# Expert stage: transposing the gathered rows' low half by DMA, a four-slot xT, and the h copy moved from ScalarE to VectorE

A Trainium2 kernel in raw Bass, reviewed for correctness before it was run.

## The reference

~~~python
import numpy as np
import jax
import jax.numpy as jnp
def _softmax(x, axis=-1):
    return jax.nn.softmax(x, axis=axis)
def _gelu(x):
    return jax.nn.gelu(x, approximate=True)
def _silu(x):
    return jax.nn.silu(x)
def _sigmoid(x):
    return jax.nn.sigmoid(x)
def _layernorm(x, axis=-1, eps=1e-05):
    m = jnp.mean(x, axis=axis, keepdims=True)
    v = jnp.var(x, axis=axis, keepdims=True)
    return (x - m) / jnp.sqrt(v + eps)
def _scatter_add(tgt, idx, src, axis=0):
    return tgt.at[idx].add(src)
def _segment_sum(src, seg, n):
    return jax.ops.segment_sum(src, seg, n)
kernel_name = 'mk_xattn_ffn_d2_seqx_r4_5405a5'
def setup_inputs(seed: int=0):
    np.random.seed(seed)
    _w = jnp.asarray
    def _rec_inputs():
        import jax
        import jax.numpy as jnp
        _rk = jax.random.key(seed)
        x = -0.0002928 + 1 * jax.random.normal(jax.random.fold_in(_rk, 1), (16, 100, 512), jnp.float32)
        _lenS = 100 - jax.random.randint(jax.random.fold_in(_rk, 7), (16,), 0, max(1, 100 // 4) + 1, jnp.int32)
        _lenS2 = 361 - jax.random.randint(jax.random.fold_in(_rk, 8), (16,), 0, max(1, 361 // 4) + 1, jnp.int32)
        _ctx_512P = jax.random.normal(jax.random.fold_in(_rk, 11), (16, 16, 128), jnp.float32)
        _ctx_512c = jax.random.dirichlet(jax.random.fold_in(_rk, 511), 0.3 * jnp.ones((16,), jnp.float32), (16, 361))
        _ctx_512t = jnp.einsum('bsk,bkd->bsd', _ctx_512c, _ctx_512P)
        _ctx_512t = _ctx_512t * jax.lax.rsqrt(jnp.mean(jnp.square(_ctx_512t)) + 1e-12) * 0.953939
        ctx_512 = 0.000227908 + 0.99994 * (_ctx_512t + 0.3 * jax.random.normal(jax.random.fold_in(_rk, 611), (16, 361, 128), jnp.float32))
        return (x, ctx_512)
    x, ctx_512 = _rec_inputs()
    def _L0_xattn_setup():
        import jax, jax.numpy as jnp
        import numpy as np
        B, S, L = (2, 256, 256)
        DIM_Q, H, K, D_C, D_CQ, R = (512, 16, 128, 128, 384, 64)
        def _rope_tables(seq_len, dim, dtype):
            inv_freq = 1.0 / 10000.0 ** (jnp.arange(0, dim, 2, dtype=dtype) / dim)
            t = jnp.arange(seq_len, dtype=dtype)
            freqs = t[:, None] * inv_freq[None, :]
            sin = jnp.repeat(jnp.sin(freqs), 2, axis=-1)
            cos = jnp.repeat(jnp.cos(freqs), 2, axis=-1)
            return (sin, cos)
        def _rotate_half(x):
            h = x.shape[-1] // 2
            return jnp.concatenate([-x[..., h:], x[..., :h]], axis=-1)
        key = jax.random.key(seed)
        ks = jax.random.split(key, 8)
        s_in = 1.0 / np.sqrt(DIM_Q)
        s_k = 1.0 / np.sqrt(K)
        s_cq = 1.0 / np.sqrt(D_CQ)
        s_c = 1.0 / np.sqrt(D_C)
        return {'hidden_q': jax.random.normal(ks[0], (B, S, DIM_Q), jnp.float32), 'kv_c': jax.random.normal(ks[1], (B, L, D_C), jnp.float32), 'Wq': jax.random.normal(ks[2], (H * K, DIM_Q), jnp.float32) * s_in, 'w_kc_q': jax.random.normal(ks[3], (H, K, D_CQ), jnp.float32) * s_k, 'w_kc_kv': jax.random.normal(ks[4], (H, K, D_C), jnp.float32) * s_k, 'W_qr': jax.random.normal(ks[5], (H, D_CQ, R), jnp.float32) * s_cq / np.sqrt(R), 'W_kr': jax.random.normal(ks[6], (H, D_C, R), jnp.float32) * s_c, 'Wo': jax.random.normal(ks[7], (DIM_Q, H * K), jnp.float32) * s_k}
    _L0_xattn_all = _L0_xattn_setup()
    _L0_xattn_in = {k: v for k, v in _L0_xattn_all.items() if k in ('Wq', 'w_kc_q', 'w_kc_kv', 'W_qr', 'W_kr', 'Wo')}
    del _L0_xattn_all
    def _L0_ffn_setup():
        import jax, jax.numpy as jnp
        import numpy as np
        GROUP_SIZE = 64
        def ternary_quant(w_fp32, g=GROUP_SIZE):
            w = w_fp32.astype(jnp.bfloat16)
            w_g = w.reshape(-1, g)
            scale = jnp.clip(jnp.mean(jnp.abs(w_g), axis=-1, keepdims=True), 1e-08, None)
            q = jnp.clip(jnp.round(w_g / scale), -1, 1)
            w_hat = (q * scale).reshape(w.shape)
            return w + jax.lax.stop_gradient(w_hat - w)
        def rms_norm(x):
            eps = jnp.finfo(x.dtype).eps.astype(jnp.float32)
            xf = x.astype(jnp.float32)
            inv = jax.lax.rsqrt(jnp.mean(xf * xf, axis=-1, keepdims=True) + eps)
            return (xf * inv).astype(x.dtype)
        key = jax.random.key(seed)
        k1, k2, k3 = jax.random.split(key, 3)
        B, S, D = (2, 512, 512)
        H = 4 * D
        x = jax.random.normal(k1, (B, S, D), dtype=jnp.float32).astype(jnp.bfloat16)
        w_gate_up = jax.random.normal(k2, (2 * H, D), dtype=jnp.float32) * 0.02
        w_proj = jax.random.normal(k3, (D, H), dtype=jnp.float32) * 0.02
        return {'x': x, 'w_gate_up': w_gate_up, 'w_proj': w_proj}
    _L0_ffn_all = _L0_ffn_setup()
    _L0_ffn_in = {k: v for k, v in _L0_ffn_all.items() if k in ('w_gate_up', 'w_proj')}
    del _L0_ffn_all
    def _L1_xattn_setup():
        import jax, jax.numpy as jnp
        import numpy as np
        B, S, H, NH, L = (2, 512, 512, 16, 128)
        HD = H // NH
        key = jax.random.key(seed)
        k1, k2, k3, k4, k5 = jax.random.split(key, 5)
        scale = 0.02
        return {'q': jax.random.normal(k1, (B, S, H), dtype=jnp.float32), 'latent_kv': jax.random.normal(k2, (B, S, L), dtype=jnp.float32), 'Wq': jax.random.normal(k3, (H, H), dtype=jnp.float32) * scale, 'Wkv_expand': jax.random.normal(k4, (2 * H, L), dtype=jnp.float32) * scale, 'Wout': jax.random.normal(k5, (H, H), dtype=jnp.float32) * scale}
    _L1_xattn_all = _L1_xattn_setup()
    _L1_xattn_in = {k: v for k, v in _L1_xattn_all.items() if k in ('Wq', 'Wkv_expand', 'Wout')}
    del _L1_xattn_all
    def _L1_ffn_setup():
        import jax
        import jax.numpy as jnp
        import numpy as np
        NUM_EXPERTS = 32
        HIDDEN = 512
        INTER = 192
        TOP_K = 8
        TAU = 0.05
        BATCH, SEQ = (2, 256)
        key = jax.random.key(seed)
        k1, k2, k3, k4 = jax.random.split(key, 4)
        return {'hidden_states': jax.random.normal(k1, (BATCH, SEQ, HIDDEN), dtype=jnp.float32), 'gate_weight': jax.random.normal(k2, (NUM_EXPERTS, HIDDEN), dtype=jnp.float32) * 0.02, 'gate_up_proj': jax.random.normal(k3, (NUM_EXPERTS, 2 * INTER, HIDDEN), dtype=jnp.float32) * 0.02, 'down_proj': jax.random.normal(k4, (NUM_EXPERTS, HIDDEN, INTER), dtype=jnp.float32) * 0.02, 'layer_alpha': jnp.array(1.0, dtype=jnp.float32)}
    _L1_ffn_all = _L1_ffn_setup()
    _L1_ffn_in = {k: v for k, v in _L1_ffn_all.items() if k in ('gate_weight', 'gate_up_proj', 'down_proj', 'layer_alpha')}
    del _L1_ffn_all
    return {'x': x, 'ctx_512': ctx_512, 'L0_xattn_Wq': _L0_xattn_in['Wq'], 'L0_xattn_w_kc_q': _L0_xattn_in['w_kc_q'], 'L0_xattn_w_kc_kv': _L0_xattn_in['w_kc_kv'], 'L0_xattn_W_qr': _L0_xattn_in['W_qr'], 'L0_xattn_W_kr': _L0_xattn_in['W_kr'], 'L0_xattn_Wo': _L0_xattn_in['Wo'], 'L0_ffn_w_gate_up': _L0_ffn_in['w_gate_up'], 'L0_ffn_w_proj': _L0_ffn_in['w_proj'], 'L1_xattn_Wq': _L1_xattn_in['Wq'], 'L1_xattn_Wkv_expand': _L1_xattn_in['Wkv_expand'], 'L1_xattn_Wout': _L1_xattn_in['Wout'], 'L1_ffn_gate_weight': _L1_ffn_in['gate_weight'], 'L1_ffn_gate_up_proj': _L1_ffn_in['gate_up_proj'], 'L1_ffn_down_proj': _L1_ffn_in['down_proj'], 'L1_ffn_layer_alpha': _L1_ffn_in['layer_alpha']}
def reference(x, ctx_512, L0_xattn_Wq, L0_xattn_w_kc_q, L0_xattn_w_kc_kv, L0_xattn_W_qr, L0_xattn_W_kr, L0_xattn_Wo, L0_ffn_w_gate_up, L0_ffn_w_proj, L1_xattn_Wq, L1_xattn_Wkv_expand, L1_xattn_Wout, L1_ffn_gate_weight, L1_ffn_gate_up_proj, L1_ffn_down_proj, L1_ffn_layer_alpha):
    import jax
    import jax.numpy as jnp
    def _L0_xattn_ref(hidden_q, kv_c, Wq, w_kc_q, w_kc_kv, W_qr, W_kr, Wo):
        import jax, jax.numpy as jnp
        import numpy as np
        B, S, L = (2, 256, 256)
        DIM_Q, H, K, D_C, D_CQ, R = (512, 16, 128, 128, 384, 64)
        def _rope_tables(seq_len, dim, dtype):
            inv_freq = 1.0 / 10000.0 ** (jnp.arange(0, dim, 2, dtype=dtype) / dim)
            t = jnp.arange(seq_len, dtype=dtype)
            freqs = t[:, None] * inv_freq[None, :]
            sin = jnp.repeat(jnp.sin(freqs), 2, axis=-1)
            cos = jnp.repeat(jnp.cos(freqs), 2, axis=-1)
            return (sin, cos)
        def _rotate_half(x):
            h = x.shape[-1] // 2
            return jnp.concatenate([-x[..., h:], x[..., :h]], axis=-1)
        b, s, _ = hidden_q.shape
        l = kv_c.shape[1]
        q_hk = (hidden_q @ Wq.T).reshape(b, s, H, K)
        q_big = jnp.einsum('bshk,hkq->bshq', q_hk, w_kc_q)
        sin, cos = _rope_tables(l, D_C, kv_c.dtype)
        kv_rope = kv_c * cos[None] + _rotate_half(kv_c) * sin[None]
        q_r = jnp.einsum('bshq,hqr->bhsr', q_big, W_qr)
        k_r = jnp.einsum('bld,hdr->bhlr', kv_rope, W_kr)
        scores = jnp.einsum('bhsr,bhlr->bhsl', q_r, k_r)
        attn = jax.nn.softmax(scores, axis=-1)
        ctx_c = jnp.einsum('bhsl,bld->bhsd', attn, kv_rope)
        ctx_lat = jnp.einsum('bhsd,hkd->bshk', ctx_c, w_kc_kv)
        out = ctx_lat.reshape(b, s, H * K) @ Wo.T
        return out
    def _L0_ffn_ref(x, w_gate_up, w_proj):
        import jax, jax.numpy as jnp
        import numpy as np
        GROUP_SIZE = 64
        def ternary_quant(w_fp32, g=GROUP_SIZE):
            w = w_fp32.astype(jnp.bfloat16)
            w_g = w.reshape(-1, g)
            scale = jnp.clip(jnp.mean(jnp.abs(w_g), axis=-1, keepdims=True), 1e-08, None)
            q = jnp.clip(jnp.round(w_g / scale), -1, 1)
            w_hat = (q * scale).reshape(w.shape)
            return w + jax.lax.stop_gradient(w_hat - w)
        def rms_norm(x):
            eps = jnp.finfo(x.dtype).eps.astype(jnp.float32)
            xf = x.astype(jnp.float32)
            inv = jax.lax.rsqrt(jnp.mean(xf * xf, axis=-1, keepdims=True) + eps)
            return (xf * inv).astype(x.dtype)
        wq_gu = ternary_quant(w_gate_up)
        gu = jnp.einsum('bsd,hd->bsh', x, wq_gu)
        gate, up = jnp.split(gu, 2, axis=-1)
        h = jax.nn.silu(gate) * up
        hn = rms_norm(h)
        wq_p = ternary_quant(w_proj)
        return jnp.einsum('bsh,dh->bsd', hn, wq_p)
    def _L1_xattn_ref(q, latent_kv, Wq, Wkv_expand, Wout):
        import jax, jax.numpy as jnp
        import numpy as np
        B, S, H, NH, L = (2, 512, 512, 16, 128)
        HD = H // NH
        b, sq, _ = q.shape
        sk = latent_kv.shape[1]
        qp = q @ Wq.T
        kv = latent_kv @ Wkv_expand.T
        k, v = jnp.split(kv, 2, axis=-1)
        qh = qp.reshape(b, sq, NH, HD).transpose(0, 2, 1, 3)
        kh = k.reshape(b, sk, NH, HD).transpose(0, 2, 1, 3)
        vh = v.reshape(b, sk, NH, HD).transpose(0, 2, 1, 3)
        inv_sqrt_d = 1.0 / jnp.sqrt(jnp.float32(HD))
        scores = jnp.einsum('bhqd,bhkd->bhqk', qh, kh) * inv_sqrt_d
        causal = jnp.tril(jnp.ones((sq, sk), dtype=bool))
        scores = jnp.where(causal, scores, jnp.finfo(scores.dtype).min)
        attn = jax.nn.softmax(scores, axis=-1)
        out = jnp.einsum('bhqk,bhkd->bhqd', attn, vh)
        out = out.transpose(0, 2, 1, 3).reshape(b, sq, H)
        return out @ Wout.T
    def _L1_ffn_ref(hidden_states, gate_weight, gate_up_proj, down_proj, layer_alpha):
        import jax
        import jax.numpy as jnp
        import numpy as np
        NUM_EXPERTS = 32
        HIDDEN = 512
        INTER = 192
        TOP_K = 8
        TAU = 0.05
        BATCH, SEQ = (2, 256)
        B, S, H = hidden_states.shape
        x = hidden_states.reshape(-1, H)
        T = x.shape[0]
        logits = x @ gate_weight.T
        probs = jax.nn.softmax(logits.astype(jnp.float32), axis=-1).astype(logits.dtype)
        topv, topi = jax.lax.top_k(probs, TOP_K)
        topv = topv / jnp.clip(topv.sum(axis=-1, keepdims=True), 1e-12)
        scaled = topv * layer_alpha.astype(topv.dtype)
        active = scaled >= TAU
        empty = ~jnp.any(active, axis=-1)
        fallback = jnp.arange(TOP_K)[None, :] == jnp.argmax(scaled, axis=-1)[:, None]
        active = active | empty[:, None] & fallback
        routing_weights = topv * active.astype(topv.dtype)
        routing_weights = routing_weights / jnp.clip(routing_weights.sum(axis=-1, keepdims=True), 1e-12)
        combine = jnp.zeros((T, NUM_EXPERTS), dtype=x.dtype)
        combine = combine.at[jnp.arange(T)[:, None], topi].add(routing_weights)
        def expert_step(acc, xs):
            w_gu, w_d, c_e = xs
            gu = x @ w_gu.T
            g, u = jnp.split(gu, 2, axis=-1)
            h = jax.nn.silu(g) * u
            acc = acc + h @ w_d.T * c_e[:, None]
            return (acc, None)
        out, _ = jax.lax.scan(expert_step, jnp.zeros_like(x), (gate_up_proj, down_proj, combine.T))
        return out.reshape(B, S, H)
    x = x + _L0_xattn_ref(_layernorm(x, axis=-1), ctx_512, L0_xattn_Wq, L0_xattn_w_kc_q, L0_xattn_w_kc_kv, L0_xattn_W_qr, L0_xattn_W_kr, L0_xattn_Wo)
    x = x + _L0_ffn_ref(_layernorm(x, axis=-1), L0_ffn_w_gate_up, L0_ffn_w_proj)
    x = x + _L1_xattn_ref(_layernorm(x, axis=-1), ctx_512, L1_xattn_Wq, L1_xattn_Wkv_expand, L1_xattn_Wout)
    x = x + _L1_ffn_ref(_layernorm(x, axis=-1), L1_ffn_gate_weight, L1_ffn_gate_up_proj, L1_ffn_down_proj, L1_ffn_layer_alpha)
    return x
_drawn_inputs = setup_inputs
def setup_inputs(seed=0):
    import zlib
    import numpy as np
    out = dict(_drawn_inputs(seed))
    spreads = {}
    factors = {'L1_xattn_Wq': 8.0,
     'L1_ffn_gate_weight': 8.0,
     'L1_ffn_gate_up_proj': 8.0,
     'L1_ffn_down_proj': 8.0}
    for name, (base, spread) in spreads.items():
        noise = np.random.default_rng([zlib.crc32(name.encode()), seed]).standard_normal(out[name].shape)
        drawn = base * np.exp(spread * noise) if base else spread * noise
        out[name] = jnp.asarray(drawn.astype(out[name].dtype))
    for name, factor in factors.items():
        out[name] = (out[name] * factor).astype(out[name].dtype)
    return out
~~~

## The kernel before

This version passed the check below.

Parts that the change does not touch are left out, as marked.

~~~python
from contextlib import ExitStack
import numpy as np
import concourse.bass as bass
from concourse import mybir
ALU = mybir.AluOpType
ACT = mybir.ActivationFunctionType
AX = mybir.AxisListType.X
F32 = mybir.dt.float32
F16 = mybir.dt.float16
BF16 = mybir.dt.bfloat16
P = 128
BATCH, SEQ, DIM = 16, 100, 512
TOK = BATCH * SEQ
KT = DIM // P
CB = 4
CH = CB * SEQ
NCH = BATCH // CB
KEYS, DC = 361, 128
KEYT = [128, 128, KEYS - 256]
HEADS, HK, DCQ, RD = 16, 128, 384, 64
GROUPS = HEADS // 4
ROWS = HEADS * SEQ
FIRST_TILE = (0, 4, 7, 10, -(-ROWS // P))
HID = 4 * DIM
HT = HID // P
QG = 64
HD = DIM // HEADS
NEXP, INTER, TOPK, TAU = 32, 192, 8, 0.05
PAIRS = NEXP // 2
LN_EPS = 1e-5
RMS_EPS = float(np.finfo(np.float32).eps)
MASKED = -1e30
# ... lines 33 to 49 left out
class Core:
# ... lines 51 to 53 left out
    def sem(self, name):
        handle = self.sems.enter_context(self.nc.semaphore(name))
# ... lines 56 to 66 left out
    def sb(self, ctx, name, shape, dt):
        return ctx.enter_context(self.nc.sbuf_tensor(name, shape, dt))
    def banks(self, ctx, name, n, dt=F32):
        return [ctx.enter_context(self.nc.psum_tensor(f"{name}{i}", [P, 512], dt)) for i in range(n)]
def constants(core, pool):
    nc, made = core.nc, core.made
    n = [0]
    def alone(ins):
        n[0] += 1
        ins.then_inc(made, 1)
        pool.wait_ge(made, n[0])
    def identity():
        alone(nc.gpsimd.memset(core.ident[:, :], 0.0))
# ... lines 80 to 96 left out
IDENT_MADE = 2
C_SCALE, KR_SCALE, N_SCALE = 256.0, 16.0, 16.0
QR_DOWN = 16.0
QP_DOWN = C_SCALE / QR_DOWN * KR_SCALE
class LayerNorm:
# ... lines 102 to 176 left out
    def high(self, act, b, p, use=None):
        act.wait_ge(self.turned.sem, self.turned.after(b if use is None else use))
        self.core.nc.scalar.activation(self.cols(self.core.hT_hi, b), self.sums(p), ACT.Copy).then_inc(self.hi.sem, 1)
    def low(self, dve, b, p, use=None):
        dve.wait_ge(self.hi.sem, self.hi.after(b if use is None else use))
        self.core.nc.vector.tensor_tensor(self.cols(self.core.hT_lo, b), self.sums(p), self.cols(self.core.hT_hi, b),
# ... lines 183 to 193 left out
def prepare(core, w):
# ... lines 195 to 197 left out
    DQT = DCQ // P
    NH, NK = 4, 4
# ... lines 200 to 211 left out
    with ExitStack() as ctx:
# ... lines 213 to 237 left out
        with nc.Block() as block:
# ... lines 239 to 279 left out
            @block.gpsimd
            def _(pool):
                identity, columns, others = constants(core, pool)
                identity()
                prod.start(pool)
                pool.wait_ge(tab_in, 32)
                half = DC // 2
                for i in range(BATCH // 2):
                    for p in range(2):
                        b = i * 2 + p
                        k = b % NK
                        pool.wait_ge(kv_in[k].sem, kv_in[k].after(b // NK))
                        nc.gpsimd.tensor_tensor(a[:, p], kv[:, k], cos[:, :, :], ALU.mult).then_inc(prod.sem, 1)
                        nc.gpsimd.tensor_tensor(s[:, p, :, 0:half], kv[:, k, :, half:DC], sin[:, :, 0:half],
                                                ALU.mult).then_inc(prod.sem, 1)
                        nc.gpsimd.tensor_tensor(s[:, p, :, half:DC], kv[:, k, :, 0:half], sin[:, :, half:DC],
                                                ALU.mult).then_inc(prod.sem, 1)
                        pool.wait_ge(prod.sem, prod.after(b))
                        pool.wait_ge(turned.sem, turned.room(b))
                        pool.wait_ge(lo.sem, lo.room(b))
                        nc.gpsimd.tensor_tensor(r[:, p], a[:, p], s[:, p], ALU.add).then_inc(roped.sem, 1)
                        pool.wait_ge(roped.sem, roped.after(b))
                        if b < BATCH // 2:
                            columns(b * NEXP * 2 // BATCH, (b + 1) * NEXP * 2 // BATCH)
# ... lines 304 to 349 left out
            def _(act):
# ... lines 351 to 355 left out
                def context_hi(i, b, p):
                    act.wait_ge(saved[p].sem, saved[p].room(i))
                    act.wait_ge(roped.sem, roped.after(b))
                    nc.scalar.activation(parts[:, p, 0], r[:, p], ACT.Copy).then_inc(hi.sem, 1)
                    act.wait_ge(turned.sem, turned.after(b))
                    nc.scalar.activation(lat_parts[:, p, 0, :], lat_cols(p), ACT.Copy).then_inc(hi.sem, 1)
                    nc.scalar.activation(parts[:, p, 2], key_cols(p), ACT.Copy).then_inc(hi.sem, 1)
                def inner_hi(h, p):
                    act.wait_ge(g_sum.sem, g_sum.after(h))
# ... lines 365 to 444 left out
UNITS = KT * 2 * HID // DIM + HT
QS_MIN = 1e-8
Q_SPLIT = 257.0 / 512.0
W2 = 16.0
GU = 6 * P
XCOLS = DIM + NEXP
TINY = 1e-12
class Ternary:
    D = 3
# ... lines 454 to 510 left out
def attention0(core, w_ternary, ln_next):
    nc = core.nc
    x, hT_hi, hT_lo = core.x_rows, core.hT_hi, core.hT_lo
    HP = HEADS // 2
    STEPS = CB * GROUPS
    LAST = NCH - 1
    D = Ternary.D
    UNITS_OF = ((2, 3), (4, 5), (6,), (7, 8), (9, 10), (11,)), ((2,), (3, 4), (5,), (6, 7), (8,), (9, 10), (11,))
    HALF = 3 * HEADS // 2
# ... lines 520 to 531 left out
    with ExitStack() as ctx:
# ... lines 533 to 544 left out
        sbank = ctx.enter_context(nc.psum_tensor("s_banks", [P, 4, 512], F32))
# ... lines 546 to 570 left out
        with nc.Block() as block:
# ... lines 572 to 852 left out
            @block.gpsimd
            def _(pool):
                def normalise(c, s):
                    pool.wait_ge(inverse.sem, inverse.after(c * STEPS + s))
                    n = len(tiles_of(s % GROUPS))
                    nc.gpsimd.tensor_tensor(pr[:, s % 3, 0:n], pr[:, s % 3, 0:n],
# ... lines 859 to 967 left out
SPLIT_COLS = 768
SPLIT_PARTS = 6
SPLITS = PAIRS * SPLIT_PARTS // NCH
class ExpertSplit:
    D = 4
# ... lines 973 to 1053 left out
H_SCALE = 16.0
NORM_AT, TURN_AT, LOW_AT = (5, 7, 9, 11), (7, 9, 11, 13), (8, 10, 12, 14)
FIRST_AT = (13, 14)
STEP_SPLITS = [range(t + (t > 4), t + (t > 4) + 1 + (t in (4, HT - 1))) for t in range(HT)]
LATE_SPLITS = [range(HT + 2 + 2 * m, HT + 4 + 2 * m) for m in range(KT - 1)] + [()]
def ffn0(core, t):
# ... lines 1060 to 1069 left out
    core.split_gu = nc.dram_tensor("split_gu", [PAIRS, P, KT, 2 * 2 * 2 * INTER], F16, kind="Internal").ap()
    core.split_d = nc.dram_tensor("split_d", [PAIRS, P, 2, 3 * DIM], F16, kind="Internal").ap()
    with ExitStack() as ctx:
# ... lines 1073 to 1080 left out
        ln = LayerNorm(core, ctx, "ln2", CB, banks=1)
        g_ps = core.banks(ctx, "gate_ps", 2)
        u_ps = core.banks(ctx, "up_ps", 2)
        d_ps = core.banks(ctx, "down_ps", 2)
# ... lines 1085 to 1092 left out
        with nc.Block() as block:
# ... lines 1094 to 1117 left out
            def _(pe):
                def up(c, t):
# ... lines 1120 to 1123 left out
                    if c and t == 0:
                        pe.wait_ge(ln.lo.sem, ln.lo.after(first(c, CB - 1)))
                    for ps, mt in ((g_ps[t % 2], t), (u_ps[t % 2], HT + t)):
                        for k in range(KT):
                            for a in (core.hT_hi, core.hT_lo):
                                last = nc.tensor.matmul(ps[:, 0:CH], weights(mt, k), a[:, k, bass.ds(c * CH, CH)],
                                                        start=(k == 0 and a is core.hT_hi),
                                                        stop=(k == KT - 1 and a is core.hT_lo))
                    last.then_inc(gu.sem, 1)
                def squares(c):
                    pe.wait_ge(summed.sem, summed.after(c * HT + HT - 1))
# ... lines 1135 to 1138 left out
                    last.then_inc(sq_turned.sem, 1)
                def down(c, m):
                    pe.wait_ge(core.down_in, 16)
                    pe.wait_ge(d_copied.sem, d_copied.room(c * KT + m))
# ... lines 1143 to 1159 left out
                def chunk(c, before):
# ... lines 1161 to 1169 left out
                    for m in range(KT):
                        down(c, m)
                        if c + 1 < NCH and m < CB - 1:
                            ln.turn(pe, first(c + 1, m + 1), (m + 1) % 2)
# ... lines 1174 to 1182 left out
            def _(act):
# ... lines 1184 to 1186 left out
                def gate(c, t):
                    n = c * HT + t
                    act.wait_ge(gu.sem, gu.after(n))
                    act.wait_ge(made.sem, made.room(n))
                    nc.scalar.activation(sg[:, t % 2, :], g_ps[t % 2][:, 0:CH], ACT.Silu).then_inc(gated.sem, 1)
                def high(c, t):
                    act.wait_ge(made.sem, made.after(c * HT + t))
# ... lines 1194 to 1232 left out
            def _(dve):
# ... lines 1234 to 1238 left out
                es.lo_done.start(dve)
                def product(c, t):
                    n = c * HT + t
                    dve.wait_ge(gated.sem, gated.after(n))
# ... lines 1243 to 1245 left out
                    nc.vector.scalar_tensor_tensor(hf[:, t % 2, :], sg[:, t % 2, :], H_SCALE, u_ps[t % 2][:, 0:CH],
                                                   ALU.mult, ALU.mult).then_inc(made.sem, 1)
                def low(c, t):
                    dve.wait_ge(act_hi.sem, act_hi.after(c * HT + t))
                    nc.vector.tensor_tensor(hh[:, 1, t, :], hf[:, t % 2, :], hh[:, 0, t, :], ALU.subtract
# ... lines 1251 to 1287 left out
                def first_low(c, j):
                    ln.low(dve, c * CB + j, j % 2, first(c, j))
                def chunk(c, before):
                    for t in range(HT + 1):
                        if before and t == 1:
                            add_rows(c - 1, KT - 1)
                        if before and t in LOW_AT:
                            b = LOW_AT.index(t)
                            ln.low(dve, (c - 1) * CB + b, b % 2, second(c - 1, b))
                        if t < HT:
                            product(c, t)
                        if t >= 1:
                            low(c, t - 1)
                            for j in STEP_SPLITS[t - 1]:
                                es.lo(dve, c, j)
# ... lines 1303 to 1351 left out
K_UP = 16.0
QK = 2 * KT
HQ = HEADS // KT
OWN = HQ - 1
LAG = 2
LAST = BATCH + LAG + 4
NORM2_FROM = 2
HB = 4
LOWEST = -1e38
# ... lines 1361 to 1393 left out
def attention1(core, ln_all):
# ... lines 1395 to 1409 left out
    row_hi, row_lo = Steps(core, "row_hi"), Steps(core, "row_lo")
    row_saved = Slots(core, "row_saved", 2, per=16)
    logits, chain, softened = core.sem("logits"), core.sem("choice"), core.sem("gate_exp")
    top, cut = core.sem("gate_top"), core.sem("gate_cut")
    core.xtab = nc.dram_tensor("xtab", [TOK, XCOLS], F32, kind="Internal").ap()
    core.acc = [nc.dram_tensor(f"acc{k}", [TOK, DIM], F32, kind="Internal").ap() for k in range(NACC)]
# ... lines 1416 to 1422 left out
    with ExitStack() as ctx:
# ... lines 1424 to 1457 left out
        sbank = ctx.enter_context(nc.psum_tensor("s1_banks", [P, HQ, 512], F32))
# ... lines 1459 to 1473 left out
        with nc.Block() as block:
            @block.sync
            def _(sp):
# ... lines 1477 to 1479 left out
                full = TOK // P * P
                for a in range(1, NACC):
                    sp.dma_start(core.acc[a][0:full, :].rearrange("(r p) d -> p r d", p=P),
                                 zero[:, 0:DIM].unsqueeze(1).to_broadcast([P, TOK // P, DIM])).then_inc(acc_set, 16)
                    sp.dma_start(core.acc[a][full:TOK, :], zero[0:TOK - full, 0:DIM]).then_inc(acc_set, 16)
                for k in range(NCH):
# ... lines 1486 to 1489 left out
                    for b in range(k * CB, (k + 1) * CB):
                        sp.wait_ge(row_lo.sem, row_lo.after(b))
                        sp.dma_start(core.xtab[b * SEQ:(b + 1) * SEQ, 0:DIM],
                                     row[:, b % 2].rearrange("p h d -> p (h d)").bitcast(F32)
                                     ).then_inc(row_saved[b % 2].sem, 16)
                sp.wait_ge(acc_set, 16 * (2 * (NACC - 1) + NCH))
                for p in range(2):
                    sp.wait_ge(row_saved[p].sem, row_saved[p].after(BATCH // 2 - 1))
# ... lines 1498 to 1747 left out
            @block.gpsimd
            def _(pool):
                nc.gpsimd.memset(zero[:, :], 0.0).then_inc(cleared, 1)
                def normalise(b):
                    pool.wait_ge(inverse.sem, inverse.after(b))
                    nc.gpsimd.tensor_tensor(pr[:, b % 3], pr[:, b % 3],
                                            sm[:, b % 3, 3, :].unsqueeze(2).to_broadcast([SEQ, HEADS, SEQ]),
                                            ALU.mult).then_inc(weighed.sem, 1)
                def row_low(b):
                    pool.wait_ge(row_hi.sem, row_hi.after(b))
                    nc.gpsimd.tensor_tensor(row[:, b % 2, 1, :], h[:, b % HB, :], row[:, b % 2, 0, :], ALU.subtract
                                            ).then_inc(row_lo.sem, 1)
# ... lines 1760 to 1939 left out
                            ln.before_root(dve, k)
                    for k, j in norms_at(s):
                        norm_low(k * CB + j)
                        norm_low(k * CB + j + 1)
                choose()
SCORE_SCALE = float(HD) ** -0.5 / K_UP
NB = 4
GU_COLS = KT * 2 * INTER
RING = 2 * GU_COLS + 5 * DIM
TILES = (TOK * TOPK - NEXP) // P + NEXP
GROUP = 4
TABLE = -(-TILES // GROUP) * GROUP
SPARE = 10
FAR = 32768.0
ROUND = 1.5 * 2.0 ** 23
NX, NACC, NO = 8, 2, 6
class ExpertWeights:
    def __init__(self, core, ctx):
        self.core, self.nc = core, core.nc
        self.ring = core.sb(ctx, "ring", [P, NB * RING], F16)
        self.w_in = Slots(core, "expert_in", NB, per=96)
    def load(self, sp, e):
        core, q, x, r = self.core, e // 2, e % 2, e % NB * RING
        d, h = r + 2 * GU_COLS, P // 2
        sem = self.w_in[e % NB].sem
        main, tail = core.split_d[q][:, :, x * DIM:(x + 1) * DIM], core.split_d[q][x * h:(x + 1) * h, :, 2 * DIM:3 * DIM]
        def pair(rows, col, n):
            return self.ring[rows, d + col * DIM:d + (col + n) * DIM]
        sp.dma_start(self.ring[:, r:d].rearrange("p (k n) -> p k n", k=KT),
                     core.split_gu[q].rearrange("p k (e n) -> p k e n", e=2)[:, :, x, :]).then_inc(sem, 16)
        sp.dma_start(pair(slice(0, P), 0, 2).rearrange("p (h n) -> p h n", h=2), main).then_inc(sem, 16)
# ... lines 1971 to 1974 left out
def route(core, t, ew, ln):
    nc = core.nc
    NU = BATCH * TOPK
    OH = 4
# ... lines 1979 to 1994 left out
    core.sources = core.sb(core.whole, "slot_sources", [P, TABLE], mybir.dt.int32)
    core.xg = core.sb(core.whole, "xg", [P, NX, XCOLS], F32)
    core.tile_tab = core.sb(core.whole, "tile_tab", [1, TABLE // GROUP, 3, GROUP], mybir.dt.int32)
    core.end_tab = core.sb(core.whole, "end_tab", [1, NEXP], mybir.dt.int32)
    core.put_tab = core.sb(core.whole, "put_tab", [1, NO], mybir.dt.int32)
    core.ident_h = core.sb(core.whole, "ident_h", [P, P], F16)
    with ExitStack() as ctx:
# ... lines 2002 to 2007 left out
        tiles = core.sb(ctx, "tile_rows", [1, 3, TABLE], F32)
        puts = core.sb(ctx, "put_counts", [1, NO], F32)
        sel = core.sb(ctx, "slot_sel", [SEQ, BATCH, NEXP], F32)
        cnt = core.sb(ctx, "tile_counts", [NEXP, 2, P], F32)
# ... lines 2012 to 2038 left out
        with nc.Block() as block:
# ... lines 2040 to 2075 left out
            def _(act):
                nc.scalar.activation(core.ident_h[:, :], core.ident[:, :], ACT.Copy)
                nc.scalar.activation(core.xg[:, :, :].rearrange("p n c -> p (n c)"),
                                     core.ones[:, 0:1].to_broadcast([P, NX * XCOLS]), ACT.Copy, scale=0.0)
                for n in range(NB):
                    d = n * RING + 2 * GU_COLS + 3 * DIM
# ... lines 2082 to 2092 left out
            @block.gpsimd
            def _(pool):
                n = [0]
                def const(ins):
# ... lines 2097 to 2099 left out
                const(nc.gpsimd.tensor_copy(tri[:, 0, :], core.unseen[0:NEXP, 0, 0:NEXP]))
                pool.wait_ge(consts, n[0])
                const(nc.gpsimd.tensor_tensor(tri[:, 1, :], tri[:, 0, :], core.ident_b[0:NEXP, 0:NEXP], ALU.add))
                assert n[0] == TRI_MADE
# ... lines 2104 to 2107 left out
                const(nc.gpsimd.iota(tile_of[:, :], [[1, TILES]], base=0, channel_multiplier=0,
                                     allow_small_or_imprecise_dtypes=True))
                pool.wait_ge(consts, n[0])
                const(nc.gpsimd.tensor_copy(iota8[:, :, :], tile_of[0:SEQ, :].unsqueeze(2).to_broadcast([SEQ, TILES, TOPK])))
                const(nc.gpsimd.tensor_copy(iota_h[:, :], tile_of[0:SEQ, :]))
# ... lines 2113 to 2116 left out
                nc.gpsimd.tensor_tensor(comb, pg, mask[:, :, :], ALU.mult).then_inc(combined, 1)
                pool.wait_ge(combined, 1)
                pool.wait_ge(factored, 1)
                nc.gpsimd.tensor_tensor(comb, comb, factor.unsqueeze(2).to_broadcast([SEQ, BATCH, NEXP]), ALU.mult
                                        ).then_inc(combined, 1)
            @block.vector
            def _(dve):
# ... lines 2124 to 2172 left out
                for b in range(BATCH):
# ... lines 2174 to 2186 left out
                    if b == 1:
# ... lines 2188 to 2200 left out
                        ts(table(2), grouped(0), float(DIM), None, ALU.add)
                        ts(puts[:, :], tile_of[0:1, 0:NO], spread[0:1, 1, 1, NEXP - 1:NEXP], -1.0 / NO, ALU.subtract, ALU.mult)
                        ts(puts[:, :], puts[:, :], (NO - 1) / (2.0 * NO), ROUND, ALU.add, ALU.add)
                        ts(core.put_tab[:, :], puts[:, :], ROUND, 16.0, ALU.subtract, ALU.mult)
                dve.wait_ge(hot_used.sem, hot_used.after(BATCH - 1))
                ts(listf[:, :], slot_list, 0.0, 2.0 * TOK, ALU.is_equal, ALU.mult)
                tt(listf[:, :], listf[:, :], slot_list, ALU.add)
                ts(core.sources[:, 0:TILES], listf[:, :], -1.0, None, ALU.add)
ROUTE_CONSTS = 10
TRI_MADE = 3
TILES_STEP = 4 + 3
AFTER_STEP = TILES_STEP + 9
PLACE_STEP = AFTER_STEP + 9
def experts(core, t, ew, out):
    nc = core.nc
    x_in = Slots(core, "slots_in", NX, per=16)
    x_turned, x_copied = Steps(core, "x2_turned"), Steps(core, "x2_copied")
    gu, gated, made = Steps(core, "gu2_sum"), Steps(core, "silu2"), Steps(core, "h2")
    h_hi, h_lo = Steps(core, "h2_hi"), Steps(core, "h2_lo")
    h_turned, h_copied = Steps(core, "h2_turned"), Steps(core, "h2_copied")
    down, weighed = Steps(core, "down2", depth=1), Steps(core, "weighed2")
    w_ready = core.sem("expert_ready")
    put = Slots(core, "rows_added", NO, per=16)
    FLAT = TOK * DIM // P
    PARTS = 8
    back, summed, stored = Slots(core, "acc_back", PARTS, per=16 * NACC), core.sem("acc_summed"), core.sem("stored")
    with ExitStack() as ctx:
        xg = core.xg
        xT = core.sb(ctx, "xT", [P, 2, 2 * KT, P], F16)
        sg = core.sb(ctx, "sg2", [P, 2, INTER], F32)
        hf = core.sb(ctx, "hf2", [P, 2, INTER], F32)
        hc = core.sb(ctx, "hc2", [P, 2, 2, INTER], F16)
        hT = core.sb(ctx, "hT2", [P, 2, 3, P], F16)
        rows = core.sb(ctx, "rows2", [P, NO, DIM], F32)
        total = [core.accT[:, :, :].rearrange("p k n -> p (k n)")]
        total += [core.sb(ctx, f"end_rows{k}", [P, FLAT], F32) for k in range(1, NACC)]
        x_ps = core.banks(ctx, "x2_ps", 2, F32)
        g_ps = core.banks(ctx, "g2_ps", 2)
        h_ps = core.banks(ctx, "h2_ps", 2, F32)
        d_ps = core.banks(ctx, "d2_ps", 2)
        def half(bank, n):
            return bank[:, 0:n * P // 2].bitcast(F16).rearrange("p (k s) -> p k s", k=n)
        def flat(ap):
            return ap.rearrange("n d -> (n d)").rearrange("(p f) -> p f", p=P)
        def piece(k):
            return slice(k * FLAT // PARTS, (k + 1) * FLAT // PARTS)
        with nc.Block() as block:
            @block.sync
            def _(sp):
                down.start(sp)
                for e in range(NEXP):
                    sp.wait_ge(ew.w_in[e % NB].sem, ew.w_in[e % NB].after(e // NB))
                    sp.sem_inc(w_ready, 1)
                    if e >= 2 and e - 2 + NB < NEXP:
                        end = sp.value_load(core.end_tab[0:1, e - 2:e - 1], min_val=1, max_val=TILES + 1)
                        sp.wait_ge(down.sem, end)
                        ew.load(sp, e - 2 + NB)
                rows_in = [sp.value_load(core.put_tab[0:1, n:n + 1], min_val=16, max_val=16 * (TILES // NO + 1))
                           for n in range(NO)]
                for n in range(NO):
                    sp.wait_ge(put[n].sem, rows_in[n])
                for k in range(PARTS):
                    for a in range(NACC):
                        sp.dma_start(total[a][:, piece(k)], flat(core.acc[a])[:, piece(k)]
                                     ).then_inc(back[k].sem, 16)
                for k in range(PARTS):
                    sp.wait_ge(summed, k + 1)
                    sp.dma_start(flat(out.rearrange("b s d -> (b s) d"))[:, piece(k)], total[0][:, piece(k)]
                                 ).then_inc(stored, 16)
                sp.wait_ge(stored, 16 * PARTS)
            @block.gpsimd
            def _(pool):
                def gather(i):
                    if i >= NX:
                        pool.wait_ge(x_turned.sem, x_turned.after(i - NX))
                    nc.gpsimd.indirect_dma_start(
                        out=xg[:, i % NX, :], out_offset=None, in_=core.xtab[:, :],
                        in_offset=bass.IndirectOffsetOnAxis(ap=core.sources[:, i:i + 1], axis=0),
                        bounds_check=TOK - 1, oob_is_err=False).then_inc(x_in[i % NX].sem, 16)
                def scatter(i):
                    pool.wait_ge(weighed.sem, weighed.after(i))
                    if i >= NACC:
                        o = i - NACC
                        pool.wait_ge(put[o % NO].sem, put[o % NO].after(o // NO))
                    nc.gpsimd.indirect_dma_start(
                        out=core.acc[i % NACC][:, :],
                        out_offset=bass.IndirectOffsetOnAxis(ap=core.sources[:, i:i + 1], axis=0),
                        in_=rows[:, i % NO, :], in_offset=None, bounds_check=TOK - 1, oob_is_err=False,
                        compute_op=ALU.add).then_inc(put[i % NO].sem, 16)
                for i in range(NX):
                    gather(i)
                for i in range(TILES):
                    scatter(i)
                    if i + NX < TILES:
                        gather(i + NX)
            @block.tensor
            def _(pe):
                place = {}
                def turn_x(i):
                    pe.wait_ge(x_in[i % NX].sem, x_in[i % NX].after(i // NX))
                    if i >= 2:
                        pe.wait_ge(x_copied.sem, x_copied.after(i - 2))
                    parts = xg[:, i % NX, 0:DIM].bitcast(F16)
                    for k in range(2 * KT):
                        last = nc.tensor.transpose(half(x_ps[i % 2], 2 * KT)[:, k, :], parts[:, k * P:(k + 1) * P],
                                                   core.ident_h[:, :])
                    last.then_inc(x_turned.sem, 1)
                def ring(i, col, n, parts=P):
                    return ew.ring[0:parts, bass.ds(place[i][0] + col, n)]
                TERMS = [(k, w, a) for k in range(KT) for w, a in ((0, 0), (0, 1), (1, 0))]
                def load_place(i):
                    _, regs = nc.values_load_multi_w_load_instructions(
                        core.tile_tab[0:1, i // GROUP, 0:2, :].rearrange("p k g -> p (k g)"),
                        engines=[mybir.EngineType.PE], min_val=0, max_val=(NB - 1) * RING,
                        skip_runtime_bounds_check_because="made from an expert's number modulo the ring's slots")
                    for g in range(GROUP):
                        place[i + g] = [regs[g], regs[GROUP + g]]
                def check_place(i):
                    place[i][1] = nc.s_assert_within(place[i][1], 1, NEXP)
                def up(i, terms):
                    if terms[0] == TERMS[0]:
                        pe.wait_ge(x_copied.sem, x_copied.after(i))
                        if i >= 2:
                            pe.wait_ge(made.sem, made.after(i - 2))
                        pe.wait_ge(w_ready, place[i][1])
                    for k, w, a in terms:
                        last = nc.tensor.matmul(g_ps[i % 2][:, 0:2 * INTER], xT[:, i % 2, a * KT + k, :],
                                                ring(i, (2 * k + w) * 2 * INTER, 2 * INTER),
                                                start=((k, w, a) == TERMS[0]), stop=((k, w, a) == TERMS[-1]))
                    if terms[-1] == TERMS[-1]:
                        last.then_inc(gu.sem, 1)
                def turn_h(i):
                    pe.wait_ge(h_lo.sem, h_lo.after(i))
                    if i >= 2:
                        pe.wait_ge(h_copied.sem, h_copied.after(i - 2))
                    out_ = half(h_ps[i % 2], 3)
                    both = hc[:, i % 2].rearrange("p h n -> p (h n)")
                    for pair in range(3):
                        last = nc.tensor.transpose(out_[:, pair, :], both[:, pair * P:(pair + 1) * P], core.ident_h[:, :])
                    last.then_inc(h_turned.sem, 1)
                def downs(i):
                    pe.wait_ge(h_copied.sem, h_copied.after(i))
                    if i >= 2:
                        pe.wait_ge(weighed.sem, weighed.after(i - 2))
                    D = 2 * GU_COLS
                    for n, (pair, col, parts) in enumerate(((0, 0, P), (0, 1, P), (1, 2, P), (1, 3, P), (2, 4, P))):
                        last = nc.tensor.matmul(d_ps[i % 2][:, :], hT[0:parts, i % 2, pair, :],
                                                ring(i, D + col * DIM, DIM, parts), start=(n == 0), stop=(n == 4))
                    last.then_inc(down.sem, 1)
                load_place(0)
                check_place(0)
# ... lines 2352 to 2368 left out
                        up(i, TERMS[9:12])
            @block.scalar
            def _(act):
                col = {}
                def silu(i):
                    act.wait_ge(gu.sem, gu.after(i))
                    if i >= 2:
                        act.wait_ge(made.sem, made.after(i - 2))
                    nc.scalar.activation(sg[:, i % 2, :], g_ps[i % 2][:, 0:INTER], ACT.Silu, scale=1.0 / W2
                                         ).then_inc(gated.sem, 1)
                def high(i):
                    act.wait_ge(made.sem, made.after(i))
                    if i >= 2:
                        act.wait_ge(h_turned.sem, h_turned.after(i - 2))
                    nc.scalar.activation(hc[:, i % 2, 0, :], hf[:, i % 2, :], ACT.Copy).then_inc(h_hi.sem, 1)
                def copy_h(i):
                    act.wait_ge(h_turned.sem, h_turned.after(i))
                    if i >= 2:
                        act.wait_ge(down.sem, down.after(i - 2))
                    nc.scalar.activation(hT[:, i % 2], half(h_ps[i % 2], 3), ACT.Copy).then_inc(h_copied.sem, 1)
                def weigh(i):
                    if i % GROUP == 0:
                        _, regs = nc.values_load_multi_w_load_instructions(
                            core.tile_tab[0:1, i // GROUP, 2, :], engines=[mybir.EngineType.Activation],
                            min_val=0, max_val=DIM + NEXP - 1,
                            skip_runtime_bounds_check_because="made from an expert's number, at most NEXP - 1")
                        for g in range(GROUP):
                            col[i + g] = regs[g]
                    act.wait_ge(down.sem, down.after(i))
                    if i >= NO:
                        act.wait_ge(put[i % NO].sem, put[i % NO].after(i // NO - 1))
                    scale = xg[:, i % NX, bass.ds(col[i], 1)]
                    nc.scalar.activation(rows[:, i % NO, :], d_ps[i % 2][:, :], ACT.Copy, scale=scale
                                         ).then_inc(weighed.sem, 1)
                for i in range(TILES + 2):
                    if i >= 2:
                        weigh(i - 2)
                    if 1 <= i < TILES + 1:
                        copy_h(i - 1)
                    if i < TILES:
                        silu(i)
                        high(i)
            @block.vector
            def _(dve):
                def copy_x(i):
                    dve.wait_ge(x_turned.sem, x_turned.after(i))
                    if i >= 2:
                        dve.wait_ge(gu.sem, gu.after(i - 2))
                    nc.vector.tensor_copy(xT[:, i % 2], half(x_ps[i % 2], 2 * KT)).then_inc(x_copied.sem, 1)
                def product(i):
                    dve.wait_ge(gated.sem, gated.after(i))
                    if i >= 2:
                        dve.wait_ge(h_lo.sem, h_lo.after(i - 2))
                    nc.vector.scalar_tensor_tensor(hf[:, i % 2, :], sg[:, i % 2, :], 1.0 / W2,
                                                   g_ps[i % 2][:, INTER:2 * INTER], ALU.mult, ALU.mult
                                                   ).then_inc(made.sem, 1)
                def low(i):
                    dve.wait_ge(h_hi.sem, h_hi.after(i))
                    nc.vector.tensor_tensor(hc[:, i % 2, 1, :], hf[:, i % 2, :], hc[:, i % 2, 0, :], ALU.subtract
                                            ).then_inc(h_lo.sem, 1)
                copy_x(0)
                for i in range(TILES):
                    if i + 1 < TILES:
                        copy_x(i + 1)
                    product(i)
                    low(i)
                for k in range(PARTS):
                    dve.wait_ge(back[k].sem, back[k].after(0))
                    nc.vector.tensor_tensor(total[0][:, piece(k)], total[0][:, piece(k)], total[1][:, piece(k)],
                                            ALU.add).then_inc(summed, 1)
def rope_tables():
    inv = (np.float32(1.0) / np.float32(10000.0) ** (np.arange(0, DC, 2, dtype=np.float32) / np.float32(DC))
           ).astype(np.float32)
    f = (np.arange(KEYS, dtype=np.float32)[:, None] * inv[None, :]).astype(np.float32)
    sin, cos = (np.repeat(fn(f), 2, axis=-1).astype(np.float32) for fn in (np.sin, np.cos))
    sin[:, :DC // 2] *= -1
    pad = ((0, 3 * P - KEYS), (0, 0))
    return np.pad(cos, pad), np.pad(sin, pad)
def build(nc, t, out):
    with ExitStack() as whole:
        core = Core(nc, whole)
        core.kv_parts = nc.dram_tensor("kv_parts", [BATCH, P, 4 * 3 * DC], F16, kind="Internal").ap()
        core.lat_parts = nc.dram_tensor("lat_parts", [P, 2, TOK], F16, kind="Internal").ap()
        core.ternary = nc.dram_tensor("ternary", [P, UNITS, DIM], BF16, kind="Internal").ap()
        core.combine = nc.dram_tensor("combine", [NEXP, TOK], F32, kind="Internal").ap()
# ... lines 2454 to 2488 left out
HEAD_ROW = (DCQ // P * HK, DCQ // P * RD, DIM, DC, DIM)
def laid_out(i):
# ... lines 2491 to 2502 left out
    t["krT"] = f["L0_xattn_W_kr"].transpose(0, 2, 1).reshape(HEADS // 2, P, DC).transpose(1, 0, 2)
    gu = f["L0_ffn_w_gate_up"].T.reshape(KT, P, 2 * HID // DIM, DIM).transpose(0, 2, 1, 3).reshape(-1, P, DIM)
    t["tern"] = np.concatenate([gu, f["L0_ffn_w_proj"].T.reshape(HT, P, DIM)])
    t["W1qT"], t["W1kvT"], t["W1oT"] = f["L1_xattn_Wq"].T, f["L1_xattn_Wkv_expand"].T, f["L1_xattn_Wout"].T
    t["gateT"], t["alpha"] = f["L1_ffn_gate_weight"].T, f["L1_ffn_layer_alpha"].reshape(1, 1)
    g, u = (f["L1_ffn_gate_up_proj"].reshape(PAIRS, 2, 2, INTER, DIM)[:, :, h] for h in range(2))
    tiles = [g[:, 0, :P], u[:, 0, :P], g[:, 1, :P], u[:, 1, :P], g[:, 0, P:], g[:, 1, P:], u[:, 0, P:], u[:, 1, P:]]
    gu = np.concatenate(tiles, axis=1).transpose(0, 2, 1)
    t["gu"] = gu.reshape(PAIRS, KT, P, GU).transpose(0, 2, 1, 3)
    d = f["L1_ffn_down_proj"].transpose(0, 2, 1).reshape(PAIRS, 2, INTER, DIM)
    d = np.concatenate([d[:, 0, :P], d[:, 1, :P], d[:, 0, P:], d[:, 1, P:]], axis=1)
    t["down"] = d.reshape(PAIRS, 3, P, DIM).transpose(0, 2, 1, 3)
    return {k: np.ascontiguousarray(v) for k, v in t.items()}
def kernel(**inputs):
# ... lines 2517 to 2520 left out
    t = {k: nc.dram_tensor(f"in_{k}", v.shape, mybir.dt.from_np(v.dtype), kind="ExternalInput").ap()
         for k, v in arrays.items()}
    out = nc.dram_tensor("out", (BATCH, SEQ, DIM), F32, kind="ExternalOutput").ap()
# ... lines 2524 to 2527 left out
~~~

## The change

The change takes load off TensorE and ScalarE in the expert loop. The high fp16 half of each gathered tile is still transposed through PSUM. The low half goes straight from `xg` to `xT` by a DMA transpose on ScalarE's queue, issued up to three tiles ahead into `NT = 4` slots with one semaphore each. VectorE, which now copies half as much of x, also takes over the copy of the transposed h.

~~~diff
--- before.py
+++ after.py
@@ -1951,9 +1951,9 @@
 TABLE = -(-TILES // GROUP) * GROUP
 SPARE = 10
 FAR = 32768.0
 ROUND = 1.5 * 2.0 ** 23
-NX, NACC, NO = 8, 2, 6
+NX, NACC, NO, NT = 8, 2, 6, 4
 class ExpertWeights:
     def __init__(self, core, ctx):
         self.core, self.nc = core, core.nc
         self.ring = core.sb(ctx, "ring", [P, NB * RING], F16)
@@ -2214,8 +2214,9 @@
 def experts(core, t, ew, out):
     nc = core.nc
     x_in = Slots(core, "slots_in", NX, per=16)
     x_turned, x_copied = Steps(core, "x2_turned"), Steps(core, "x2_copied")
+    lo_turned = Slots(core, "x2_lo_turned", NT, per=16)
     gu, gated, made = Steps(core, "gu2_sum"), Steps(core, "silu2"), Steps(core, "h2")
     h_hi, h_lo = Steps(core, "h2_hi"), Steps(core, "h2_lo")
     h_turned, h_copied = Steps(core, "h2_turned"), Steps(core, "h2_copied")
     down, weighed = Steps(core, "down2", depth=1), Steps(core, "weighed2")
@@ -2225,9 +2226,9 @@
     PARTS = 8
     back, summed, stored = Slots(core, "acc_back", PARTS, per=16 * NACC), core.sem("acc_summed"), core.sem("stored")
     with ExitStack() as ctx:
         xg = core.xg
-        xT = core.sb(ctx, "xT", [P, 2, 2 * KT, P], F16)
+        xT = core.sb(ctx, "xT", [P, NT, 2 * KT, P], F16)
         sg = core.sb(ctx, "sg2", [P, 2, INTER], F32)
         hf = core.sb(ctx, "hf2", [P, 2, INTER], F32)
         hc = core.sb(ctx, "hc2", [P, 2, 2, INTER], F16)
         hT = core.sb(ctx, "hT2", [P, 2, 3, P], F16)
@@ -2271,9 +2272,11 @@
             @block.gpsimd
             def _(pool):
                 def gather(i):
                     if i >= NX:
-                        pool.wait_ge(x_turned.sem, x_turned.after(i - NX))
+                        o = i - NX
+                        pool.wait_ge(x_turned.sem, x_turned.after(o))
+                        pool.wait_ge(lo_turned[o % NT].sem, lo_turned[o % NT].after(o // NT))
                     nc.gpsimd.indirect_dma_start(
                         out=xg[:, i % NX, :], out_offset=None, in_=core.xtab[:, :],
                         in_offset=bass.IndirectOffsetOnAxis(ap=core.sources[:, i:i + 1], axis=0),
                         bounds_check=TOK - 1, oob_is_err=False).then_inc(x_in[i % NX].sem, 16)
@@ -2300,10 +2303,10 @@
                     pe.wait_ge(x_in[i % NX].sem, x_in[i % NX].after(i // NX))
                     if i >= 2:
                         pe.wait_ge(x_copied.sem, x_copied.after(i - 2))
                     parts = xg[:, i % NX, 0:DIM].bitcast(F16)
-                    for k in range(2 * KT):
-                        last = nc.tensor.transpose(half(x_ps[i % 2], 2 * KT)[:, k, :], parts[:, k * P:(k + 1) * P],
+                    for k in range(KT):
+                        last = nc.tensor.transpose(half(x_ps[i % 2], KT)[:, k, :], parts[:, k * P:(k + 1) * P],
                                                    core.ident_h[:, :])
                     last.then_inc(x_turned.sem, 1)
                 def ring(i, col, n, parts=P):
                     return ew.ring[0:parts, bass.ds(place[i][0] + col, n)]
@@ -2322,10 +2325,11 @@
                         pe.wait_ge(x_copied.sem, x_copied.after(i))
                         if i >= 2:
                             pe.wait_ge(made.sem, made.after(i - 2))
                         pe.wait_ge(w_ready, place[i][1])
+                        pe.wait_ge(lo_turned[i % NT].sem, lo_turned[i % NT].after(i // NT))
                     for k, w, a in terms:
-                        last = nc.tensor.matmul(g_ps[i % 2][:, 0:2 * INTER], xT[:, i % 2, a * KT + k, :],
+                        last = nc.tensor.matmul(g_ps[i % 2][:, 0:2 * INTER], xT[:, i % NT, a * KT + k, :],
                                                 ring(i, (2 * k + w) * 2 * INTER, 2 * INTER),
                                                 start=((k, w, a) == TERMS[0]), stop=((k, w, a) == TERMS[-1]))
                     if terms[-1] == TERMS[-1]:
                         last.then_inc(gu.sem, 1)
@@ -2380,13 +2384,14 @@
                     act.wait_ge(made.sem, made.after(i))
                     if i >= 2:
                         act.wait_ge(h_turned.sem, h_turned.after(i - 2))
                     nc.scalar.activation(hc[:, i % 2, 0, :], hf[:, i % 2, :], ACT.Copy).then_inc(h_hi.sem, 1)
-                def copy_h(i):
-                    act.wait_ge(h_turned.sem, h_turned.after(i))
-                    if i >= 2:
-                        act.wait_ge(down.sem, down.after(i - 2))
-                    nc.scalar.activation(hT[:, i % 2], half(h_ps[i % 2], 3), ACT.Copy).then_inc(h_copied.sem, 1)
+                def turn_lo(i):
+                    act.wait_ge(x_in[i % NX].sem, x_in[i % NX].after(i // NX))
+                    if i >= NT:
+                        act.wait_ge(gu.sem, gu.after(i - NT))
+                    nc.scalar.dma_start_transpose(xT[:, i % NT, KT:2 * KT], xg[:, i % NX, DIM // 2:DIM].bitcast(F16)
+                                                  ).then_inc(lo_turned[i % NT].sem, 16)
                 def weigh(i):
                     if i % GROUP == 0:
                         _, regs = nc.values_load_multi_w_load_instructions(
                             core.tile_tab[0:1, i // GROUP, 2, :], engines=[mybir.EngineType.Activation],
@@ -2399,23 +2404,30 @@
                         act.wait_ge(put[i % NO].sem, put[i % NO].after(i // NO - 1))
                     scale = xg[:, i % NX, bass.ds(col[i], 1)]
                     nc.scalar.activation(rows[:, i % NO, :], d_ps[i % 2][:, :], ACT.Copy, scale=scale
                                          ).then_inc(weighed.sem, 1)
+                for i in range(NT - 1):
+                    turn_lo(i)
                 for i in range(TILES + 2):
                     if i >= 2:
                         weigh(i - 2)
-                    if 1 <= i < TILES + 1:
-                        copy_h(i - 1)
+                    if i + NT - 1 < TILES:
+                        turn_lo(i + NT - 1)
                     if i < TILES:
                         silu(i)
                         high(i)
             @block.vector
             def _(dve):
                 def copy_x(i):
                     dve.wait_ge(x_turned.sem, x_turned.after(i))
+                    if i >= NT:
+                        dve.wait_ge(gu.sem, gu.after(i - NT))
+                    nc.vector.tensor_copy(xT[:, i % NT, 0:KT], half(x_ps[i % 2], KT)).then_inc(x_copied.sem, 1)
+                def copy_h(i):
+                    dve.wait_ge(h_turned.sem, h_turned.after(i))
                     if i >= 2:
-                        dve.wait_ge(gu.sem, gu.after(i - 2))
-                    nc.vector.tensor_copy(xT[:, i % 2], half(x_ps[i % 2], 2 * KT)).then_inc(x_copied.sem, 1)
+                        dve.wait_ge(down.sem, down.after(i - 2))
+                    nc.vector.tensor_copy(hT[:, i % 2], half(h_ps[i % 2], 3)).then_inc(h_copied.sem, 1)
                 def product(i):
                     dve.wait_ge(gated.sem, gated.after(i))
                     if i >= 2:
                         dve.wait_ge(h_lo.sem, h_lo.after(i - 2))
@@ -2426,13 +2438,16 @@
                     dve.wait_ge(h_hi.sem, h_hi.after(i))
                     nc.vector.tensor_tensor(hc[:, i % 2, 1, :], hf[:, i % 2, :], hc[:, i % 2, 0, :], ALU.subtract
                                             ).then_inc(h_lo.sem, 1)
                 copy_x(0)
-                for i in range(TILES):
+                for i in range(TILES + 1):
                     if i + 1 < TILES:
                         copy_x(i + 1)
-                    product(i)
-                    low(i)
+                    if i >= 1:
+                        copy_h(i - 1)
+                    if i < TILES:
+                        product(i)
+                        low(i)
                 for k in range(PARTS):
                     dve.wait_ge(back[k].sem, back[k].after(0))
                     nc.vector.tensor_tensor(total[0][:, piece(k)], total[0][:, piece(k)], total[1][:, piece(k)],
                                             ALU.add).then_inc(summed, 1)
~~~

## The check

The check is the build for the chip, then a run in the instruction-level simulator with its race detector on. The run must end, and the outputs must be finite and agree with the reference within bounds. The ways it can end:

A. it passes
B. a data race: two accesses to the same memory (SBUF, PSUM or DRAM) that nothing orders, a PSUM bank conflict among them
C. a semaphore race: a wait that different increments can meet, or an increment or clear that is not ordered with a wait and can change what the wait sees
D. deadlock or hang: instructions wait on each other for ever, whether the build finds the cycle, the simulator stops, or the run times out
E. NaN or inf turns up in an output or on the way
F. wrong values: finite, but they differ from the reference by more than the check allows
G. a read of memory that was never written or still holds another tile's data, or an access out of bounds
H. the build refuses the kernel: no space, an operand or instruction that the hardware rules do not allow, or a check of the builder such as low-precision accumulation
I. the chip stops the program with an error

## The review, before the run

**DMA transpose (least trusted).** The source `xg[:, i % NX, DIM // 2:DIM].bitcast(F16)` is [128, 512]. The destination `xT[:, i % NT, KT:2 * KT]` is [128, 4, 128].
- The matmul needs `xT[p, KT+k, s] = lo[s, 128k+p]`. This is the natural reading of a wide transpose folded into 128-row blocks, but nothing shown proves that the builder takes a 3-D output or folds it this way.
- The Trainium skill's DMA page asks for an HWDGE queue, a 2-byte dtype, partitions in multiples of 16, 32-byte alignment and an SBUF destination. ScalarE's queue, F16 and 128 partitions fit.
- Slot strides are 2176 B in `xg` and 2048 B in `xT`, and both half offsets are 1024 B. All are multiples of 32, so only the tensors' base addresses are open.
- All the transposes added here use one queue, so they form one stream.

**xg reuse.** The readers of slot i are the PE transposes (high half), the DMA (low half) and `weigh` (gate column). `gather(i+8)` waits for `x_turned` and `lo_turned[o % NT]` with `o = i`. It also follows `scatter(i)`, which waits for `weighed.after(i)`. All three readers are covered.

**xT reuse.** `copy_x(i)` and `turn_lo(i)` write disjoint halves, and both wait for `gu.after(i - NT)`, the last reader of the slot. `up` waits for `x_copied` and `lo_turned`. Both halves are written before every read, so nothing is read uninitialised.

**Semaphore counts.**
- `lo_turned[i % 4]` gets 16 per use, and `after(i // 4)` matches.
- Two uses are never in flight together. `turn_lo(i+4)` waits for `gu(i)`, and `up(i)` has already waited for use i.
- Pool's wait in `gather(i+8)` comes late: `turn_lo(i+4)` precedes `weigh(i)` on ScalarE, so the next use may already be counting. The threshold can still be met only by use i, because the next increments are ordered after it through PE. A very strict checker might object.
- `x_in` now has two waiters, PE and ScalarE. The next gather follows both.

**Deadlock.**
- ScalarE trip i runs `weigh(i-2)`, `turn_lo(i+3)`, `silu(i)`, `high(i)`. `turn_lo(i+3)` needs `gu(i-1)` and gather i+3. That gather follows scatter i-5, whose chain is older.
- The transpose for `up(i)` was issued in trip i-3, or in the prologue for tiles 0 to 2. The first eight gathers wait for nothing.
- VectorE trip i runs `copy_x(i+1)`, `copy_h(i-1)`, `product(i)`, `low(i)`. `copy_h(i-1)` needs `turn_h(i-1)`, which needs `low(i-1)` from the previous trip, and `down(i-3)`.
- A new dependency is that `copy_h(i-1)` stands behind `copy_x(i+1)`. PE would lock up only if it ran `downs(i-1)` before `turn_x(i+1)`. PE's loop is not shown. ScalarE's `weigh(i-2)` at the head of trip i suggests `downs` lags by two, which is safe.
- The extra VectorE trip performs the last `copy_h(TILES-1)`. ScalarE's conditions issue each `turn_lo` exactly once.

**PSUM.**
- `half(x_ps, KT)` uses 256 fp32 columns, matching the four remaining transposes.
- `turn_x` waits for `x_copied(i-2)` and `turn_h` for `h_copied(i-2)`.
- The four tensors' eight banks stay separate. ScalarE and VectorE share only `g_ps`, ordered by `gated`, so moving `copy_h` adds no bank conflict.

**hT and hc.** `copy_h` waits for `down(i-2)`. `high` keeps its own `h_turned(i-2)` wait, so it does not rely on the removed ScalarE copy.

**Space.** `xT` grows from 4 to 8 KiB per partition. The ring (44 KiB), `xg` (17), `rows` (12), `accT` (25 if it holds 6400 fp32) and `end_rows` (25) dominate the visible use. With other persistent tensors it could be close to 208 KiB but probably fits. Four more semaphores bring this stage to about 40.

**Numerics.** The DMA moves bits, and an F16 copy on VectorE is exact. `DIM//2` fp32 columns are exactly the 512 low fp16 values, in the same order as the old `k = KT..2KT-1`. Rows a gather skips hold zeros or older finite data, as before.

Chances: A 0.64, B 0.04, C 0.07, D 0.07, E 0.01, F 0.05, G 0.02, H 0.09, I 0.01.

Forecast: A.

## The result

The version passed the check. It also gave the right result on a Trainium2 chip.

## Which parts matter

Each of these was run through the same check:

- the change without its part at lines 2275 to 2305 (from `pool.wait_ge(x_turned.sem, x_turned.after(i - NX))`) of the kernel before: passed the check
- the change without its part at lines 2415 to 2434 (from `if i >= 2:`) of the kernel before: read memory that it had not written, or went out of bounds ("RuntimeError: Attempt to read data for psum tensor x2_ps0 (id: 32) accessed memory that's potentially conflicting with /   - ln2_ps0 (line 70, ")

## Why

**x_ps: writer and reader shrank together.** `turn_x` now writes `KT` = 4 blocks, which `half(x_ps[i % 2], KT)` puts in the first 4·128/2 = 256 fp32 columns of the bank. `copy_x` reads the same 256 columns. The run without lines 2415 to 2434 decides this place. There the old `copy_x` still read `half(x_ps[i % 2], 2 * KT)`, all 512 columns, while PE wrote half of them. The simulator stopped on `x2_ps0`, with bytes "potentially conflicting with" `ln2_ps0`, a tensor of an earlier stage. That version also had no `copy_h` on any engine and used `xT[:, i % 2]` against a reader on `i % NT`. The read failed first, so the run says nothing about those two.

**The opposite mismatch is harmless.** The run without lines 2275 to 2305 put back eight transposes in `turn_x` and removed Pool's wait on `lo_turned`. It passed. Eight blocks written and four read is wasted work, because the first four lie at the same place in both views.

**xg under the DMA.** The same run shows that `pool.wait_ge(lo_turned[o % NT].sem, lo_turned[o % NT].after(o // NT))` is not what orders the low half's reader against the next gather. In the loop, `gather(i + NX)` comes after `scatter(i)`, which waits for `weighed.after(i)`. `weigh(i)` waits for `down.after(i)`. `downs(i)` waits for `h_copied(i)`, which goes back through `h_turned`, `h_lo`, `h_hi`, `made`, `gated` and `gu` to `up(i)`. `up(i)` itself waits for `lo_turned` of tile i. The DMA has therefore finished reading before the gather is issued, and the explicit wait repeats an order that already holds.

**xT slots.** `turn_lo(i)` and `copy_x(i)` write disjoint halves and wait for `gu.after(i - NT)`, the last reader of that slot. `up(i)` waits for `x_copied` and for the slot's own semaphore. In trip i, ScalarE issues `turn_lo(i + 3)`, which needs `gu.after(i - 1)`. `silu(i - 1)` on the same engine had already waited for that, so the `gu` wait does not hold ScalarE up and repeats what program order already gives. On VectorE, `copy_x(i + 1)` likewise follows `product(i - 1)`, whose wait for `gated` stands behind `gu(i - 1)`. The explicit waits name the slot's last reader, so they would also hold if the trips were reordered. A wait for `gu(i)` in `turn_lo(i)` would deadlock, because `up(i)` waits for that transpose (not run).

**lo_turned counts.** Each use adds 16. Use i + 4 is issued after `gu(i)`, which follows the PE wait for use i, so two uses of one slot's semaphore never count at once. One semaphore for the whole stream would have lost this (not run).

**Trips.** The prologue issues tiles 0 to 2 and trip i issues tile i + 3 while it exists, so each tile is issued once. VectorE runs `TILES + 1` trips so that the last one does `copy_h(TILES - 1)`. With `range(TILES)`, `downs` of the last tile would wait for an `h_copied` that never comes (not run). `copy_h(i - 1)` needs `low(i - 1)`, from the trip before. `weigh(i - 2)` at the head of ScalarE's trip i needs `copy_h(i - 2)`, which stands ahead of `product(i - 1)` on VectorE.

**Layout.** The build accepts the DMA transpose into the 3-D `xT[:, i % NT, KT:2 * KT]`, and the passing values agree with block k of the low half landing where the old PE transpose put it. The low half holds only what the fp16 high half leaves over and the check's bounds are not printed, so how firmly the values prove this is not shown.

The evidence leaves some things open. PE's loop is among the omitted lines, so its order is known only to be workable. No run isolates the move of `copy_h`, the `gu` waits or `NT = 4`. Nothing shows how close SBUF is to full or whether the change is faster.

## On a chip

A simulator pass alone may leave open the silent corruption that the Trainium skill's "DMA: Bandwidth & Descriptors" page describes for DMA transposes in flight on two streams. The expert-stage code shown issues its DMA transposes from ScalarE's queue only, which is one stream. The chip run reported above also gave the right result, though it does not show how often it was repeated.

## The review in hindsight

The forecast was right. Two steps carried it. The first was the PSUM count, "`half(x_ps, KT)` uses 256 fp32 columns, matching the four remaining transposes". The run that kept the old `copy_x` fails at just that match. The second was the slot count for `lo_turned`, where use i + 4 is placed behind `gu(i)` and so behind the wait for use i.

The place named as least trusted, a DMA transpose with a 3-D output, was a fair doubt that the code could not close. The build settled that the 3-D output is accepted, and the values agree with the folding within the check's bounds.

One step was right but could have gone further. Under "xg reuse" the review noted that the gather "also follows `scatter(i)`, which waits for `weighed.after(i)`", but used that for `weigh` and left the DMA to the new wait. Following `weighed` back to `up(i)` shows that it covers the DMA as well, as the run without that wait confirms. The same chain means that the late Pool wait, given as a reason for C, finds its threshold already met.

The remark on `downs` lagging by two was an inference about omitted lines, and was marked as such.

## What to carry to other kernels

When part of a PSUM tile's work moves to another path, narrow the writer and the reader together: here a reader left at full width was refused for touching another tensor's bytes, while a writer left at full width passed. When a new DMA reads a buffer that is refilled, follow the existing waits back from the refill before judging a new wait necessary or missing; here the chain through `weighed` already covered it. Keep DMA transposes on one stream, or make the later stream wait for the earlier one's full count, as the Trainium skill's "DMA: Bandwidth & Descriptors" page requires.
